# A change to a kernel

A Trainium2 kernel in raw Bass for eight cores. Each change is traced through the code before it is run; then its result is given, and at the end why.

## The inputs

From the reference program:

~~~python
kernel_name = 'mk_adaln_d1_jaxref_2048_075c8a'
~~~

The reference program's inputs, by name, type and shape, before any split over the cores:

~~~text
L0_attn_x: float32 [4, 2048, 2048]
L0_attn_wq: float32 [2048, 2048]
L0_attn_wk: float32 [2048, 2048]
L0_attn_wv: float32 [2048, 2048]
L0_attn_wo: float32 [2048, 2048]
L0_ffn_w1: float32 [8192, 2048]
L0_ffn_w2: float32 [8192, 2048]
L0_ffn_w3: float32 [2048, 8192]
L0_c: float32 [4, 2048]
L0_wmod: float32 [2048, 12288]
~~~

## The kernel

This version passes the check below. Parts that the changes do not touch are left out, as marked.

~~~python
import math
from contextlib import ExitStack
import numpy as np
import concourse.bass as bass
import concourse.mybir as mybir
from concourse.bass_utils import run_bass_kernel_spmd
F32 = mybir.dt.float32
BF16 = mybir.dt.bfloat16
AF = mybir.ActivationFunctionType
ALU = mybir.AluOpType
AX = mybir.AxisListType
B, T, D, NH, HD = 4, 2048, 2048, 16, 128
DFF = 8192
NKC = D // 128
NFC = DFF // 128
OWN = 1024
NTT = OWN // 128
SCALE_S = 1.0 / math.sqrt(HD)
MAGIC = 12582912.0
MODV = (2, 4, 3, 5)
TWO_PI = 2.0 * math.pi
CW1 = float(np.float32(TWO_PI))
# ... lines 23 to 25 left out
PI_HALF = float(np.float32(math.pi / 2))
PI_HALF_LO = float(np.float64(math.pi / 2) - np.float64(np.float32(math.pi / 2)))
PI_F = float(np.float32(math.pi))
NU = NH * NTT
# ... lines 30 to 56 left out
ITEMS = []
# ... lines 58 to 65 left out
INDEX = {it: n for n, it in enumerate(ITEMS)}
FREED = []
for n, it in enumerate(ITEMS):
    FREED.append(n // 2 + 1)
DONE = {it: n + 1 for it, n in INDEX.items()}
ROPE_ORDER = [n for n, it in enumerate(ITEMS) if it[0] in "KQ"]
ROPED = {ITEMS[n]: m for m, n in enumerate(ROPE_ORDER)}
PIECES = [("k", 0), ("q", 0)]
# ... lines 74 to 77 left out
PIECE = {pc: n for n, pc in enumerate(PIECES)}
def piece_item(n):
    kind, i = PIECES[n]
    return {"k": ("K", i, 3), "q": ("Q", i, 1), "m": ("M", i // 2, 0)}[kind]
def piece_done(n):
    return DONE[piece_item(n)]
UNIT_OF = {it: u for u in range(NU) for it in unit_items(u) if it}
PIECES_AT = {u: [n for n in range(5, len(PIECES))
                 if UNIT_OF.get(piece_item(n - 5), -1) + 1 == u] for u in range(NU)}
ABS_AT = [range(9 * u // 4, min(256, 9 * (u + 1) // 4)) for u in range(NU)]
ON_DVE = [n % 9 in (1, 4, 7) for n in range(256)]
ABS_CNT = [sum(1 for m in range(n + 1) if ON_DVE[m] == ON_DVE[n]) for n in range(256)]
NABS_D = sum(ON_DVE)
NABS = 256 - NABS_D
def build(nc):
    x_d = nc.dram_tensor("x", [T, D], F32, kind="ExternalInput").ap()
    cvec_d = nc.dram_tensor("cvec", [128, NKC], F32, kind="ExternalInput").ap()
    pos_d = nc.dram_tensor("pos", [1, T], F32, kind="ExternalInput").ap()
    wmc_d = nc.dram_tensor("wmc", [8, 128, NKC, 512], F32, kind="ExternalInput").ap()
    wmr_d = nc.dram_tensor("wmr", [D, 4 * D], F32, kind="ExternalInput").ap()
    wq_d = nc.dram_tensor("wq", [NH, 128, NKC, 128], F32, kind="ExternalInput").ap()
    wk_d = nc.dram_tensor("wk", [NH, 128, NKC, 128], F32, kind="ExternalInput").ap()
    wv_d = nc.dram_tensor("wv", [4, 128, NKC, 512], F32, kind="ExternalInput").ap()
    wo_d = nc.dram_tensor("wo", [4, 128, NKC, 512], F32, kind="ExternalInput").ap()
    w1_d = nc.dram_tensor("w1", [NFC, 128, NKC * 128], F32, kind="ExternalInput").ap()
    w2_d = nc.dram_tensor("w2", [NFC, 128, NKC * 128], F32, kind="ExternalInput").ap()
    w3_d = nc.dram_tensor("w3", [4 * 16, 128, 4 * 512], F32, kind="ExternalInput").ap()
    out_d = nc.dram_tensor("out", [OWN, D], F32, kind="ExternalOutput").ap()
    y_d = nc.dram_tensor("yspill", [NH, 128, OWN], BF16, kind="Internal").ap()
    x2_d = nc.dram_tensor("x2spill", [OWN, D], F32, kind="Internal").ap()
    row_d = nc.dram_tensor("modrow", [4, D], F32, kind="Internal").ap()
# ... lines 109 to 113 left out
    def sb(name, shape, dtype, kb):
        return nc.alloc_sbuf_tensor_at(name, shape, dtype, offset=base + int(kb * 1024)).ap()
    idf = sb("idf", [128, 128], F32, 0)
    onf = sb("onf", [128, 128], F32, 0.5)
    idb = sb("idb", [128, 128], BF16, 1)
    smat = sb("smat", [128, NKC * 32], BF16, 1.25)
    accw = sb("accw", [128, 384], F32, 2.25)
# ... lines 121 to 129 left out
    wss = sb("wss", [128, 4], F32, 4.34375)
    wsm = sb("wsm", [128, 4], F32, 4.375)
    rws = sb("rws", [128, 4], F32, 4.40625)
    tk = sb("tk", [128, 16], F32, 4.4375)
    d1c = sb("d1c", [128, 8], F32, 4.5)
    d2c = sb("d2c", [128, 8], F32, 4.53125)
# ... lines 136 to 173 left out
    hff = sb("hff", [128, NFC * OWN], BF16, 5)
    q12 = sb("q12", [128, NKC * OWN], BF16, 133)
    wld = sb("wld", [128, 4 * 1024], F32, 165)
    wld0 = sb("wld0", [128, 4 * 1024], F32, 113)
    sqacc = sb("sqacc", [128, 1024], F32, 181)
    tern = sb("tern", [128, 3 * 2048], BF16, 185)
    ubuf = sb("ubuf", [128, 1024], F32, 197)
    du1 = sb("du1", [128, 1024], F32, 201)
    mxb = sb("mxb", [128, 1024], BF16, 205)
    dgb = sb("dgb", [128, 1024], F32, 157)
    sbc = sb("sbc", [128, 1024], F32, 133)
    qt3 = [sb("qt3%d" % i, [128, 1024], F32, kb) for i, kb in enumerate((137, 153, 141, 181))]
    gbb = sb("gbb", [128, 2048], F32, 145)
    etmp = sb("etmp", [128, 2 * 512], F32, 153)
    xo = [sb("xoa%d" % i, [128, 512], F32, 157 + 2 * i) for i in range(4)]
    xo += [sb("xob%d" % i, [128, 512], F32, 197 + 2 * i) for i in range(4)]
    dg1 = [sb("dg1a", [128, 128], F32, 207), sb("dg1b", [128, 128], F32, 205)]
    assert base + int(207.5 * 1024) <= nc.sbuf_top
    PA = nc.alloc_psum_tensor("PA", [128, 2048], F32).ap()
    PB = nc.alloc_psum_tensor("PB", [128, 1024], F32).ap()
    PC = nc.alloc_psum_tensor("PC", [128, 1024], F32).ap()
    stack = ExitStack()
    def sem(name):
        return stack.enter_context(nc.semaphore(name))
    def sems(name, n):
        return [sem("%s%d" % (name, i)) for i in range(n)]
# ... lines 200 to 212 left out
    v_ws, v_ev, v_x2 = sem("v_ws"), sem("v_ev"), sem("v_x2")
# ... lines 214 to 216 left out
    v_t, v_tern, v_u1, v_h, v_mx = sem("v_t"), sem("v_tern"), sem("v_u1"), sem("v_h"), sem("v_mx")
    v_bd, v_qt, v_q3, v_acc, v_out = sem("v_bd"), sem("v_qt"), sem("v_q3"), sem("v_acc"), sem("v_out")
# ... lines 219 to 221 left out
    a_abs, a_std2, a_qs, a_sq2 = sem("a_abs"), sem("a_std2"), sem("a_qs"), sem("a_sq2")
    a_rt, a_qm, a_q12, a_mg, a_su, a_sqh, a_bd = (
        sem("a_rt"), sem("a_qm"), sem("a_q12"), sem("a_mg"), sem("a_su"), sem("a_sqh"), sem("a_bd"))
    p_sq, p_init = sem("p_sq"), sem("p_init")
    pe_mod, pe_ln, pe_g, pe_s, pe_t = (
        sem("pe_mod"), sem("pe_ln"), sem("pe_g"), sem("pe_s"), sem("pe_t"))
    pe_ws, pe_wo, pe_qt, pe_du, pe_f, pe_bd = (
        sem("pe_ws"), sem("pe_wo"), sem("pe_qt"), sem("pe_du"), sem("pe_f"), sem("pe_bd"))
    pe_f2, pe_acc = sem("pe_f2"), sem("pe_acc")
    def part(t, i, n):
        return t[:, i * n:(i + 1) * n]
    G = [part(PC, 0, 512), part(PC, 1, 512)]
    TB = [part(PB, 0, 512).bitcast(BF16), part(PB, 1, 512).bitcast(BF16)]
    LNB = [part(PA, i, 512).bitcast(BF16) for i in range(4)] + TB
# ... lines 236 to 238 left out
    U1 = [PA[:, 0:1024], PB[:, :]]
    U2 = [PA[:, 1024:2048], PC[:, :]]
    ACC = [part(PA, i, 512) for i in range(4)] + [part(PB, i, 512) for i in range(2)] + G
# ... lines 242 to 245 left out
    LAST_PROJ = DONE[("Q", 15, 1)]
    mxt, amx, ainv, s3, dd, ms, rs3, m3 = [part(tok8, i, 8) for i in range(8)]
    def freed_for(items):
        need = [0, 0]
        for it in items:
            n = INDEX[it]
            need[n % 2] = max(need[n % 2], FREED[n])
        return need
    def chunk(n):
        return flat[n // 128][(n % 128) * 131072:(n % 128 + 1) * 131072].rearrange(
            "(p n) -> p n", p=128)
    def ring_of(tau, hf):
        if tau >= 128:
            return 380 + 2 * (tau - 128) + hf
        return 3 * tau + hf - 4 if tau >= 2 else tau
    def weights(tau, hf):
        return part(wld0, 2 * tau + hf, 1024) if tau < 2 else part(wld, ring_of(tau, hf) % 4, 1024)
    RING = [(tau, 2) for tau in range(2)]
    RING += [(tau, hf) for tau in range(2, 128) for hf in range(3)]
    RING += [(tau, hf) for tau in range(128, 192) for hf in range(2)]
    def sync_program(e):
# ... lines 267 to 281 left out
        def load_abs(n):
            e.dma_start(out=part(absr, n % 4, 1024), in_=chunk(n)).then_inc(abs_ld[n % 4], 16)
# ... lines 284 to 323 left out
        for tt in range(NTT):
# ... lines 325 to 338 left out
        def slot_free(n):
            m = n - 4
            if m < 0:
                e.wait_ge(v_h2, 2 * NTT)
            elif RING[m][1] == 2:
                e.wait_ge(a_abs, NABS + RING[m][0] + 1)
            else:
                e.wait_ge(v_t, 2 * RING[m][0] + RING[m][1] + 1)
        def load_tile(tau):
            src = (w1_d, w2_d)[tau % 2][tau // 2] if tau < 128 else w3_d[tau - 128]
            for hf in range(2 if tau >= 2 else 0):
                n = ring_of(tau, hf)
                slot_free(n)
                e.dma_start(out=part(wld, n % 4, 1024),
                            in_=part(src, hf, 1024)).then_inc(w_ld[n % 4], 16)
            if tau < 128:
                n = ring_of(tau, 2)
                slot_free(n)
                e.dma_start(out=part(wld, n % 4, 1024),
                            in_=chunk(256 + tau)).then_inc(w_ld[n % 4], 16)
        for tau in range(128):
            load_tile(tau)
        def load_x2(m):
            dgq, tt = m // 8, m % 8
            e.dma_start(out=xo[tt][:, :],
                        in_=x2_d[tt * 128:(tt + 1) * 128, dgq * 512:(dgq + 1) * 512]).then_inc(
                x2_ld[tt], 16)
        def store_out(m):
            dgq, tt = m // 8, m % 8
            e.wait_ge(v_out, m + 1)
            e.dma_start(out=out_d[tt * 128:(tt + 1) * 128, dgq * 512:(dgq + 1) * 512],
                        in_=xo[tt][:, :]).then_inc(out_st[tt], 16)
        for j in range(64):
            load_tile(128 + j)
            if j == 4:
                e.wait_ge(pe_f, 256)
                e.wait_ge(row_st, 64 * 4)
                e.dma_start(out=gbb[:, :],
                            in_=row_d[3:4, :].broadcast_to((128, D))).then_inc(gb_ld, 16)
                e.wait_ge(pe_bd, 3)
                e.wait_ge(x2_st[0], 16 * 4)
                e.wait_ge(x2_st[1], 16 * 4)
                for m in range(8):
                    load_x2(m)
            if j % 16 == 4 and j > 16:
                for tt in range(8):
# ... lines 385 to 388 left out
        for tt in range(8):
            store_out(24 + tt)
        for tt in range(8):
            e.wait_ge(out_st[tt], 16 * 4)
    def gpsimd_program(e):
        def load_mod(m):
            if m >= 4:
                e.wait_ge(pe_mod, m - 3)
            e.dma_start(out=part(mring, m % 4, NKC * 512),
                        in_=wmc_d[m].rearrange("p k n -> p (k n)")).then_inc(mod_ld[m % 4], 16)
        def load_piece(n):
            kind, i = PIECES[n]
            if n >= 5:
                e.wait_ge(pe_g, piece_done(n - 5))
            if kind == "m":
                v, kc = MODV[i // 16] - 2, i % 16
                src = wmr_d[kc * 128:(kc + 1) * 128, v * D:(v + 1) * D]
            else:
                src = (wk_d if kind == "k" else wq_d)[i].rearrange("p k n -> p (k n)")
            e.dma_start(out=part(wrg, n % 5, 2048), in_=src).then_inc(wr_ld[n % 5], 16)
        def load_wv(g, q):
            if g:
                e.wait_ge(pe_g, DONE[("V", g - 1, 15)])
            e.dma_start(out=part(wvb, q, 2048),
                        in_=wv_d[g][:, 4 * q:4 * q + 4, :].rearrange("p k n -> p (k n)")).then_inc(
                wv_ld[q], 16)
        def load_wo(c, q):
            e.dma_start(out=part(wob[c], q, 2048),
                        in_=wo_d[c][:, 4 * q:4 * q + 4, :].rearrange("p k n -> p (k n)")).then_inc(
                wo_ld[c], 16)
        def rotate(kind, h, t):
# ... lines 420 to 436 left out
            e.tensor_tensor(out=dst[0:64, cs], in0=src[0:64, :], in1=rt2[:, :],
                            op=ALU.add).then_inc(p_kq)
        for m in range(7):
            load_mod(m)
# ... lines 441 to 464 left out
            for it in unit_items(u):
                if it and it[0] in "KQ":
                    rotate(*it)
        e.wait_ge(a_qs, NTT)
        e.memset(sqacc[:, :], 0.0).then_inc(p_init)
        e.wait_ge(p_init, 1)
        for f in range(NFC):
            e.wait_ge(a_sqh, f + 1)
            if f:
                e.wait_ge(p_sq, f)
            e.tensor_tensor(out=sqacc[:, :], in0=sqacc[:, :], in1=ubuf[:, :],
                            op=ALU.add).then_inc(p_sq)
    def vector_program(e):
        e.memset(cst[:, 0:1], 1e-5)
        e.memset(cst[:, 1:2], 1e-6)
        e.memset(cst[:, 2:3], MAGIC)
        e.memset(cst[:, 3:4], -MAGIC)
        e.memset(tab[:, 3:4], 10000.0)
        e.memset(onf[:, :], 1.0).then_inc(v_const)
        hl2 = hl.rearrange("p (k t) -> p k t", t=2)
        e.wait_ge(a_silu, 1)
# ... lines 486 to 489 left out
        e.tensor_copy(out=smat.rearrange("p (k t) -> p k t", t=32),
                      in_=hl2[:, :, 0:1].broadcast_to((128, NKC, 32))).then_inc(v_hl)
        e.wait_ge(ld_small, 80)
        e.tensor_copy(out=idb[:, :], in_=idf[:, :]).then_inc(v_hl)
        e.wait_ge(a_rope, 6)
        for q in range(4):
# ... lines 496 to 501 left out
            e.tensor_scalar(out=rn[:, :], in0=ra[:, :], scalar1=R2PI, scalar2=MAGIC,
                            op0=ALU.mult, op1=ALU.add).then_inc(v_rope)
            e.wait_ge(v_rope, n + 2)
            e.tensor_scalar_add(out=rn[:, :], in0=rn[:, :], scalar1=-MAGIC).then_inc(v_rope)
# ... lines 506 to 508 left out
            e.scalar_tensor_tensor(out=rr[:, :], in0=rn[:, :], scalar=-CW1, in1=ra[:, :],
                                   op0=ALU.mult, op1=ALU.add).then_inc(v_rope)
            for i, cw in enumerate((CW2, CW3)):
                e.wait_ge(v_rope, n + 4 + i)
                e.scalar_tensor_tensor(out=rr[:, :], in0=rn[:, :], scalar=-cw, in1=rr[:, :],
                                       op0=ALU.mult, op1=ALU.add).then_inc(v_rope)
            e.wait_ge(v_rope, n + 6)
            if tb == 0:
# ... lines 517 to 519 left out
            else:
                e.tensor_scalar(out=ra[:, :], in0=rr[:, :], scalar1=-PI_F, scalar2=CW1,
                                op0=ALU.is_lt, op1=ALU.mult).then_inc(v_rope)
                e.wait_ge(v_rope, n + 7)
                e.tensor_tensor(out=rr[:, :], in0=rr[:, :], in1=ra[:, :], op=ALU.add).then_inc(v_rope)
            e.wait_ge(v_rope, n + 8)
            e.tensor_scalar(out=ra[:, :], in0=rr[:, :], scalar1=PI_F, scalar2=-CW1,
                            op0=ALU.is_gt, op1=ALU.mult).then_inc(v_rope)
            e.wait_ge(v_rope, n + 9)
            e.tensor_tensor(out=rr[:, :], in0=rr[:, :], in1=ra[:, :], op=ALU.add).then_inc(v_rope)
            e.wait_ge(v_rope, n + 10)
            e.tensor_scalar(out=rr[:, :], in0=rr[:, :], scalar1=-PI_F, scalar2=PI_F,
                            op0=ALU.max, op1=ALU.min).then_inc(v_rope)
        def ln_evict(m):
            tg, kp = m // 8, m % 8
            e.wait_ge(pe_ln, m + 1)
            for kc in (2 * kp, 2 * kp + 1):
                e.tensor_scalar(out=h_sb[:, kc * T + tg * 512:kc * T + (tg + 1) * 512],
                                in0=part(LNB[m % 6], kc % 2, 512), scalar1=modc[:, kc:kc + 1],
                                scalar2=modc[:, 16 + kc:17 + kc], op0=ALU.mult,
                                op1=ALU.add).then_inc(v_ln)
        def ln_stats(t):
            q = t % 4
            if t >= 4 and t % 2 == 0:
                e.wait_ge(v_ag, t - 2)
            e.wait_ge(x_ld[q], 16 * (t // 4 + 1))
            for c in range(4):
                i = e.bn_stats(out=st4[:, q * 24 + c * 6:q * 24 + (c + 1) * 6],
                               in_=xrg[:, q * 2048 + c * 512:q * 2048 + (c + 1) * 512])
            i.then_inc(v_bn)
        def ln_means(p):
            if p >= 2:
                e.wait_ge(v_rs, 2 * p - 2)
                e.wait_ge(a_std, p - 1)
            e.wait_ge(v_bn, 2 * p + 2)
            for q in (2 * p % 4, 2 * p % 4 + 1):
                e.bn_aggr(out=mv4[:, 2 * q:2 * q + 2], in_=part(st4, q, 24)).then_inc(v_ag)
        def ln_scales(p):
            q = 2 * p % 4
            e.wait_ge(a_std, p + 1)
            if p >= 2:
                e.wait_ge(v_xh, 2 * p - 2)
            e.reciprocal(out=ln4[:, 4 + q:6 + q], in_=ln4[:, q:q + 2]).then_inc(v_rs)
            e.wait_ge(v_rs, 2 * p + 1)
            e.scalar_tensor_tensor(out=ln4[:, 8 + q:10 + q],
                                   in0=mv4.rearrange("p (q t) -> p q t", t=2)[:, q:q + 2, 0],
                                   scalar=-1.0, in1=ln4[:, 4 + q:6 + q], op0=ALU.mult,
                                   op1=ALU.mult).then_inc(v_rs)
            e.wait_ge(v_rs, 2 * p + 2)
        def ln_apply(t):
            q = t % 4
            if t >= 6:
                e.wait_ge(pe_ln, 8 * ((t - 6) // 4 + 1))
            e.tensor_scalar(out=xh[t % 6], in0=part(xrg, q, 2048), scalar1=ln4[:, 4 + q:5 + q],
                            scalar2=ln4[:, 8 + q:9 + q], op0=ALU.mult, op1=ALU.add).then_inc(v_xh)
        def ln_pair(p):
            ln_stats(2 * p)
            ln_stats(2 * p + 1)
            ln_means(p)
            ln_scales(p)
            ln_apply(2 * p)
            ln_apply(2 * p + 1)
# ... lines 582 to 629 left out
        def unit_evict(it):
            if it and it[0] == "M":
                add_row(it[1])
        def copy_t(u):
            for hf in range(2):
                e.wait_ge(pe_t, 2 * u + hf + 1)
                e.tensor_copy(out=ptr4[:, 8 * hf:8 * hf + 8, u % 4 * 128:(u % 4 + 1) * 128],
                              in_=TB[hf].rearrange("p (k s) -> p k s", k=8)).then_inc(v_tc)
        def abs_sum(n):
            e.wait_ge(abs_ld[n % 4], 16 * (n // 4 + 1))
            e.tensor_reduce(out=accw[:, n:n + 1], in_=part(absr, n % 4, 1024), axis=AX.X,
                            op=ALU.add, apply_absolute_value=True).then_inc(v_abs)
# ... lines 642 to 667 left out
        def residual(tt, c):
            xt = part(xres, tt % 2, 2048)
            if c == 0:
                e.wait_ge(xr_ld[tt % 2], 16 * (tt // 2 + 1))
            e.wait_ge(pe_wo, 4 * tt + 2 * c + 2)
            if tt or c:
                e.wait_ge(v_x2, 2 * tt + c)
            e.tensor_tensor(out=atmp[:, :], in0=part(PA, c, 1024), in1=part(gab, c, 1024),
                            op=ALU.mult).then_inc(v_ev)
            e.wait_ge(v_ev, 2 * tt + c + 1)
            e.tensor_tensor(out=part(xt, c, 1024), in0=part(xt, c, 1024), in1=atmp[:, :],
                            op=ALU.add).then_inc(v_x2)
        def modulate(tt):
            h2 = h2b[tt % 2][:, :]
            if tt == 0:
                e.wait_ge(cs_ld, 32)
            if tt >= 2:
                e.wait_ge(a_qs, tt - 1)
            e.wait_ge(a_mean, tt + 1)
            e.scalar_tensor_tensor(out=h2, in0=part(xres, tt % 2, 2048), scalar=mv[:, 0:1],
                                   in1=cbb[:, :], op0=ALU.add, op1=ALU.mult).then_inc(v_h2)
            e.wait_ge(a_std2, tt + 1)
            e.reciprocal(out=mv[:, 3:4], in_=mv[:, 2:3]).then_inc(v_rs2)
            e.wait_ge(v_rs2, tt + 1)
            e.wait_ge(v_h2, 2 * tt + 1)
            e.scalar_tensor_tensor(out=h2, in0=h2, scalar=mv[:, 3:4], in1=sbb[:, :],
                                   op0=ALU.mult, op1=ALU.add).then_inc(v_h2)
            e.wait_ge(v_h2, 2 * tt + 2)
            if tt:
                e.wait_ge(v_tk, 6 * tt)
            e.tensor_reduce(out=tk[:, 1:2], in_=h2, axis=AX.X, op=ALU.max,
                            apply_absolute_value=True).then_inc(v_mx2)
        def token_scale(tt):
            n = 6 * tt
            if tt == 0:
                e.wait_ge(pe_ws, 1)
                e.tensor_scalar(out=wsm[:, 0:2], in0=G[0][:, 0:2], scalar1=1.0 / (DFF * D),
                                scalar2=1e-5, op0=ALU.mult, op1=ALU.max).then_inc(v_ws)
                e.wait_ge(v_ws, 2)
                e.reciprocal(out=rws[:, 0:2], in_=wsm[:, 0:2]).then_inc(v_ws)
            e.wait_ge(a_rt, tt + 1)
            e.reciprocal(out=tk[:, 3:4], in_=tk[:, 2:3]).then_inc(v_tk)
            e.wait_ge(v_mx2, tt + 1)
            e.wait_ge(v_tk, n + 1)
            e.tensor_scalar(out=tk[:, 4:5], in0=tk[:, 1:2], scalar1=tk[:, 3:4], scalar2=1e-5,
                            op0=ALU.mult, op1=ALU.max).then_inc(v_tk)
            e.wait_ge(v_tk, n + 2)
            e.reciprocal(out=tk[:, 5:6], in_=tk[:, 4:5]).then_inc(v_tk)
            if tt:
                e.wait_ge(a_qm, tt)
# ... lines 718 to 729 left out
        def put_du(tt):
            e.wait_ge(pe_du, tt + 1)
            e.tensor_copy(out=part(du1, tt, 128), in_=G[1][:, 0:128]).then_inc(v_du)
        e.wait_ge(ga_ld, 16)
        for tt in range(NTT + 1):
# ... lines 735 to 739 left out
            if tt >= 2:
                put_du(tt - 2)
            if tt < NTT:
                modulate(tt)
        def make_tern(tau):
            if 3 <= tau < 131:
                e.wait_ge(pe_f, 2 * (tau - 3) + (2 if tau > 3 else 3))
            elif tau >= 131 and tau % 16 == 2:
                e.wait_ge(pe_acc, 8 * ((tau - 131) // 16 + 1))
            elif tau >= 131:
                e.wait_ge(pe_f2, 15 * ((tau - 131) // 16) + (tau - 131) % 16 + 1)
            tn = part(tern, tau % 3, 2048)
            for hf in range(2):
                e.wait_ge(a_mg, 2 * tau + hf + 1)
                e.tensor_scalar(out=part(tn, hf, 1024), in0=weights(tau, hf),
                                scalar1=MAGIC, scalar2=-1.0, op0=ALU.subtract,
                                op1=ALU.max).then_inc(v_t)
            e.wait_ge(v_t, 2 * tau + 2)
            e.tensor_scalar_min(out=tn, in0=tn, scalar1=1.0).then_inc(v_tern)
        def gate_mult(f):
            e.wait_ge(pe_f, 4 * f + 4)
            e.wait_ge(a_su, f + 1)
            e.tensor_tensor(out=part(hff, f, OWN), in0=ubuf[:, :], in1=U2[f % 2],
                            op=ALU.mult).then_inc(v_h)
            e.wait_ge(v_h, f + 1)
            if f:
                e.wait_ge(v_mx, 2 * f)
                e.tensor_tensor(out=mxb[:, :], in0=mxb[:, :], in1=part(hff, f, OWN),
                                op=ALU.max).then_inc(v_mx)
            else:
                e.tensor_copy(out=mxb[:, :], in_=part(hff, 0, OWN)).then_inc(v_mx)
            e.wait_ge(v_mx, 2 * f + 1)
            e.scalar_tensor_tensor(out=mxb[:, :], in0=part(hff, f, OWN), scalar=-1.0,
                                   in1=mxb[:, :], op0=ALU.mult, op1=ALU.max).then_inc(v_mx)
        e.wait_ge(a_qs, NTT - 1)
        make_tern(0)
        make_tern(1)
        put_du(NTT - 1)
        e.wait_ge(v_du, NTT)
        for f in range(NFC):
            if f:
                gate_mult(f - 1)
            if f == NFC - 1:
                e.wait_ge(a_abs, NABS + 128)
                e.tensor_reduce(out=wss[:, 2:3], in_=accw[:, 256:384], axis=AX.X,
                                op=ALU.add).then_inc(v_ws)
                e.wait_ge(pe_ws, 2)
                e.tensor_scalar(out=wsm[:, 2:3], in0=PA[:, 0:1], scalar1=1.0 / (DFF * D),
                                scalar2=1e-5, op0=ALU.mult, op1=ALU.max).then_inc(v_ws)
                e.wait_ge(v_ws, 5)
                e.reciprocal(out=rws[:, 2:3], in_=wsm[:, 2:3]).then_inc(v_ws)
            if f < NFC - 1:
                make_tern(2 * f + 2)
            e.wait_ge(pe_f, 4 * f + 2 if f else 3)
            if f:
                e.wait_ge(p_sq, f)
            e.tensor_tensor(out=ubuf[:, :], in0=U1[f % 2], in1=du1[:, :],
                            op=ALU.mult).then_inc(v_u1)
            make_tern(2 * f + 3 if f < NFC - 1 else 128)
        gate_mult(NFC - 1)
        e.wait_ge(pe_bd, 1)
        e.tensor_reduce(out=mxt, in_=PA[:, 0:512].bitcast(BF16).rearrange("p (t n) -> p t n", t=8),
                        axis=AX.X, op=ALU.max, apply_absolute_value=True).then_inc(v_bd)
        e.wait_ge(v_bd, 1)
        e.tensor_tensor(out=mxt, in0=mxt, in1=d2c[:, :], op=ALU.mult).then_inc(v_bd)
        e.wait_ge(v_bd, 2)
        e.tensor_scalar_max(out=amx, in0=mxt, scalar1=1e-8).then_inc(v_bd)
        e.wait_ge(v_bd, 3)
        e.reciprocal(out=ainv, in_=amx).then_inc(v_bd)
        e.wait_ge(v_bd, 4)
        e.scalar_tensor_tensor(out=s3, in0=ainv, scalar=127.0, in1=d2c[:, :], op0=ALU.mult,
                               op1=ALU.mult).then_inc(v_bd)
        e.wait_ge(v_bd, 5)
        e.tensor_tensor(out=dgb.rearrange("p (t n) -> p t n", t=8),
                        in0=idf.unsqueeze(1).broadcast_to((128, 8, 128)),
                        in1=s3.unsqueeze(2).broadcast_to((128, 8, 128)), op=ALU.mult).then_inc(v_bd)
        make_tern(129)
        e.wait_ge(pe_bd, 2)
        e.tensor_copy(out=sbc[:, :], in_=PA[:, 1024:2048]).then_inc(v_bd)
        e.wait_ge(v_bd, 7)
        def quant3(k3):
            if k3 == 3:
                e.wait_ge(pe_bd, 3)
            elif k3 % 2 and k3 >= 4:
                e.wait_ge(a_q3, k3 // 2 - 1)
            e.tensor_tensor(out=qt3[k3 % 4][:, :], in0=part(hff, k3, OWN), in1=sbc[:, :],
                            op=ALU.mult).then_inc(v_qt)
            if k3 % 2 == 0:
                e.wait_ge(v_qt, k3 + 1)
                e.tensor_scalar(out=part(hff, k3, OWN), in0=qt3[k3 % 4][:, :], scalar1=MAGIC,
                                scalar2=MAGIC, op0=ALU.add, op1=ALU.subtract).then_inc(v_q3)
        def out_scale():
            e.tensor_tensor(out=dd, in0=d2c[:, :], in1=d2c[:, :], op=ALU.mult).then_inc(v_bd)
            e.wait_ge(pe_bd, 3)
            e.wait_ge(v_bd, 8)
            e.scalar_tensor_tensor(out=ms, in0=PB[:, 0:8], scalar=1.0 / DFF, in1=dd, op0=ALU.mult,
                                   op1=ALU.mult).then_inc(v_bd)
        def out_scale2():
            e.wait_ge(a_bd, 1)
            e.reciprocal(out=rs3, in_=ms).then_inc(v_bd)
            e.wait_ge(v_bd, 10)
            e.tensor_tensor(out=m3, in0=mxt, in1=rs3, op=ALU.mult).then_inc(v_bd)
            e.wait_ge(v_bd, 11)
            e.tensor_scalar(out=m3, in0=m3, scalar1=1e-5, scalar2=1.0 / 127.0, op0=ALU.max,
                            op1=ALU.mult).then_inc(v_bd)
            e.wait_ge(v_bd, 12)
            e.tensor_scalar_mul(out=m3, in0=m3, scalar1=wsm[:, 2:3]).then_inc(v_bd)
            e.wait_ge(v_bd, 13)
            e.wait_ge(gb_ld, 16)
        def finish(m):
            dgq, tt = m // 8, m % 8
            if m == 0:
                e.wait_ge(a_q3, NFC // 2)
            e.wait_ge(pe_acc, m + 1)
            e.scalar_tensor_tensor(out=part(etmp, m % 2, 512), in0=ACC[tt], scalar=m3[:, tt:tt + 1],
                                   in1=part(gbb, dgq, 512), op0=ALU.mult,
                                   op1=ALU.mult).then_inc(v_acc)
            e.wait_ge(x2_ld[tt], 16 * (dgq + 1))
            e.wait_ge(v_acc, m + 1)
            e.tensor_tensor(out=xo[tt][:, :], in0=xo[tt][:, :], in1=part(etmp, m % 2, 512),
                            op=ALU.add).then_inc(v_out)
        for j in range(64):
            if j < 16:
# ... lines 863 to 873 left out
    def scalar_program(e):
        e.wait_ge(v_const, 1)
        e.activation(out=tab[:, 4:5], in_=tab[:, 3:4], func=AF.Ln).then_inc(a_rope)
        e.wait_ge(ld_small, 80)
        e.wait_ge(a_rope, 1)
# ... lines 879 to 881 left out
        e.wait_ge(a_rope, 3)
        e.activation(out=tab[:, 6:7], in_=tab[:, 5:6], func=AF.Exp, scale=-1.0 / 64.0).then_inc(a_rope)
        e.activation(out=tab[:, 7:8], in_=tab[:, 7:8], func=AF.Exp, scale=-1.0 / 64.0).then_inc(a_rope)
        e.wait_ge(a_rope, 5)
        e.activation(out=tab[:, 7:8], in_=tab[:, 7:8], func=AF.Identity,
                     scale=tab[:, 2:3]).then_inc(a_rope)
        e.activation(out=cvec[:, NKC:2 * NKC], in_=cvec[:, 0:NKC], func=AF.Silu).then_inc(a_silu)
        for q in range(4):
            e.wait_ge(v_rope, 11 * q + 11)
            e.activation(out=(cosT, sinT)[q % 2][:, (q // 2) * 1024:(q // 2 + 1) * 1024],
                         in_=rr[:, :], func=AF.Sin).then_inc(a_rope)
        def ln_std(p):
            q = 2 * p % 4
            e.wait_ge(v_ag, 2 * p + 2)
            if p >= 2:
                e.wait_ge(v_rs, 2 * p - 2)
            e.activation(out=ln4[:, q:q + 2],
                         in_=mv4.rearrange("p (q t) -> p q t", t=2)[:, q:q + 2, 1],
                         func=AF.Sqrt, bias=cst[:, 0:1]).then_inc(a_std)
        def ln_evict(m):
            tg, kp = m // 8, m % 8
            e.wait_ge(pe_ln, m + 1)
            for kc in (2 * kp, 2 * kp + 1):
                e.activation(out=h_sb[:, kc * T + tg * 512:kc * T + (tg + 1) * 512],
                             in_=part(LNB[m % 6], kc % 2, 512), func=AF.Identity,
                             scale=modc[:, kc:kc + 1], bias=modc[:, 16 + kc:17 + kc]).then_inc(a_ln)
# ... lines 908 to 949 left out
        def abs_sum(n, buf, ld, cnt):
            e.wait_ge(ld, cnt)
            e.activation(out=buf, in_=buf, func=AF.Abs, accum_out=accw[:, n:n + 1]).then_inc(a_abs)
# ... lines 953 to 987 left out
        def square2(tt):
            e.wait_ge(v_h2, 2 * tt + 2)
            if tt >= 2:
                e.wait_ge(pe_qt, 2 * tt - 2)
            e.activation(out=qtb[tt % 2][:, :], in_=h2b[tt % 2][:, :], func=AF.Square,
                         accum_out=tk[:, 7:8]).then_inc(a_sq2)
            e.wait_ge(a_sq2, tt + 1)
            e.activation(out=tk[:, 2:3], in_=tk[:, 7:8], func=AF.Sqrt, scale=1.0 / D,
                         bias=cst[:, 1:2]).then_inc(a_rt)
        def quantise(tt):
            e.wait_ge(v_tk, 6 * tt + 4)
            e.activation(out=h2b[tt % 2][:, :], in_=h2b[tt % 2][:, :], func=AF.Identity,
                         scale=tk[:, 6:7], bias=cst[:, 2:3]).then_inc(a_qm)
            e.wait_ge(a_qm, tt + 1)
            e.activation(out=qtb[tt % 2][:, :], in_=h2b[tt % 2][:, :], func=AF.Identity,
                         bias=cst[:, 3:4]).then_inc(a_qs)
        def copy_q(tt):
            for hf in range(2):
                e.wait_ge(pe_qt, 2 * tt + hf + 1)
                e.activation(out=q123[:, 8 * hf:8 * hf + 8, tt * 128:(tt + 1) * 128],
                             in_=TB[hf].rearrange("p (k s) -> p k s", k=8),
                             func=AF.Identity).then_inc(a_q12)
        def round_w(tau):
            col = tau % 2 if tau < 128 else 2
            if tau == 0:
                e.wait_ge(v_ws, 3)
            elif tau == 128:
                e.wait_ge(v_ws, 6)
            if tau < 2:
                e.wait_ge(w0_ld[tau], 32)
            for hf in range(2):
                n = ring_of(tau, hf)
                if tau >= 2:
                    e.wait_ge(w_ld[n % 4], 16 * (n // 4 + 1))
                e.activation(out=weights(tau, hf), in_=weights(tau, hf), func=AF.Identity,
                             scale=rws[:, col:col + 1], bias=cst[:, 2:3]).then_inc(a_mg)
            if 2 <= tau < 128:
                sum_w3(tau)
        def sum_w3(tau):
            n = ring_of(tau, 2)
            abs_sum(256 + tau, part(wld, n % 4, 1024), w_ld[n % 4], 16 * (n // 4 + 1))
        def square_h(f):
            e.wait_ge(v_h, f + 1)
            e.activation(out=ubuf[:, :], in_=part(hff, f, OWN), func=AF.Square).then_inc(a_sqh)
        for tt in range(NTT + 1):
            if tt == NTT - 1:
# ... lines 1034 to 1040 left out
                copy_q(tt - 2)
            if tt < NTT:
                square2(tt)
        copy_q(NTT - 1)
        sum_w3(0)
        sum_w3(1)
        for f in range(NFC):
            if f:
                square_h(f - 1)
            if f < NFC - 1:
                round_w(2 * f + 2)
            e.wait_ge(v_u1, f + 1)
            e.activation(out=ubuf[:, :], in_=ubuf[:, :], func=AF.Silu).then_inc(a_su)
            round_w(2 * f + 3 if f < NFC - 1 else 128)
        square_h(NFC - 1)
        round_w(129)
        for j in range(62):
            round_w(130 + j)
            if j < 16:
                for k3 in (4 * j + 1, 4 * j + 3):
                    e.wait_ge(v_qt, k3 + 1)
                    e.activation(out=qt3[k3 % 4][:, :], in_=qt3[k3 % 4][:, :], func=AF.Identity,
                                 bias=cst[:, 2:3]).then_inc(a_m3)
                    e.wait_ge(a_m3, k3 // 2 + 1)
                    e.activation(out=part(hff, k3, OWN), in_=qt3[k3 % 4][:, :], func=AF.Identity,
                                 bias=cst[:, 3:4]).then_inc(a_q3)
            if j == 1:
                e.wait_ge(v_bd, 9)
                e.activation(out=ms, in_=ms, func=AF.Sqrt, bias=cst[:, 1:2]).then_inc(a_bd)
    def tensor_program(e):
        e.wait_ge(v_hl, 4)
        for m in range(8):
            e.wait_ge(mod_ld[m % 4], 16 * (m // 4 + 1))
            for nt in range(4):
# ... lines 1075 to 1095 left out
        def bank_wait(n):
            if n >= 2:
                e.wait_ge(g_free[n % 2], FREED[n - 2])
# ... lines 1099 to 1130 left out
        def mod_rows(i):
            n = INDEX[("M", i, 0)]
            bank_wait(n)
            for r in range(2):
                pc = PIECE[("m", 2 * i + r)]
                kc = (2 * i + r) % 16
                e.wait_ge(wr_ld[pc % 5], 16 * (pc // 5 + 1))
                for j in range(4):
                    ins = e.matmul(G[n % 2][32 * j:32 * j + 32, :], part(smat, kc, 32),
                                   part(part(wrg, pc % 5, 2048), j, 512),
                                   start=(r == 0), stop=(r == 1))
            ins.then_inc(pe_g)
        def item(it):
            if it is None:
                return
            if it[0] == "AV":
                weigh_values(it[1])
            elif it[0] == "M":
                mod_rows(it[1])
            else:
                project(*it)
        def scores(u):
            h, i = u // 8, u % 8
            if i == 0:
                e.wait_ge(p_kq, 6 * (h + 1))
            if u:
                e.wait_ge(a_exp, u)
            for kb in range(4):
                ins = e.matmul(part(PA, kb, 512), part(part(qsb, h % 2, OWN), i, 128),
                               part(part(ksb, h % 2, T), kb, 512), start=True, stop=True)
            ins.then_inc(pe_s)
        def transpose_p(u):
            e.wait_ge(v_norm, u + 1)
            for hf in range(2):
                if u:
                    e.wait_ge(v_tc, 2 * u - 1 + hf)
                for j in range(8):
                    i = e.matmul(part(TB[hf], j, 128), part(part(pex, u % 2, 2048), 8 * hf + j, 128),
                                 idb[:, :], is_transpose=True)
                i.then_inc(pe_t)
# ... lines 1171 to 1189 left out
        def transpose_q(tt):
            e.wait_ge(a_qs, tt + 1)
            for hf in range(2):
                if tt:
                    e.wait_ge(a_q12, 2 * tt - 1 + hf)
                for j in range(8):
                    i = e.matmul(part(TB[hf], j, 128), part(qtb[tt % 2], 8 * hf + j, 128),
                                 idb[:, :], is_transpose=True)
                i.then_inc(pe_qt)
            e.wait_ge(v_dg, tt + 1)
            if tt:
                e.wait_ge(v_du, tt)
            e.matmul(G[1][:, 0:128], onf[:, :], dg1[tt % 2][:, :], start=True, stop=True).then_inc(pe_du)
        e.wait_ge(y_ld, 48)
        for b, cnt in enumerate(freed_for([("AV", p, 0) for p in range(60, 64)])):
            e.wait_ge(g_free[b], cnt)
        e.wait_ge(a_exp, NU)
        for tt in range(NTT):
            for c in range(4):
# ... lines 1209 to 1217 left out
                if tt == 0 and c == 1:
                    e.wait_ge(v_ws, 1)
                    e.matmul(G[0][:, 0:2], onf[:, :], wss[:, 0:2], start=True,
                             stop=True).then_inc(pe_ws)
                if tt >= 2 and c == 3:
                    transpose_q(tt - 2)
        transpose_q(NTT - 2)
        def product(f, w, us, th):
            tn = part(tern, (2 * f + w) % 3, 2048)
            for kc in range(NKC):
                i = e.matmul(part(us[f % 2], th, 512), part(tn, kc, 128),
                             q12[:, kc * OWN + th * 512:kc * OWN + (th + 1) * 512],
                             start=(kc == 0), stop=(kc == NKC - 1))
            i.then_inc(pe_f)
        e.wait_ge(a_q12, 8)
        e.wait_ge(v_ev, 16)
        for w, us in enumerate((U1, U2)):
            e.wait_ge(v_tern, w + 1)
            product(0, w, us, 0)
        transpose_q(NTT - 1)
        e.wait_ge(a_q12, 16)
        e.wait_ge(v_du, NTT)
        for f in range(NFC):
            for w, us in enumerate((U1, U2)):
                e.wait_ge(v_tern, 2 * f + w + 1)
                if f >= 2:
                    e.wait_ge((v_u1, v_h)[w], f - 1)
                for th in range(0 if f else 1, 2):
                    product(f, w, us, th)
                if f == NFC - 1 and w == 0:
                    e.wait_ge(v_h, NFC - 1)
                    e.wait_ge(v_ws, 4)
                    e.matmul(PA[:, 0:1], onf[:, :], wss[:, 2:3], start=True,
                             stop=True).then_inc(pe_ws)
        e.wait_ge(v_mx, 2 * NFC)
        e.wait_ge(v_ws, 5)
        for tt in range(8):
            i = e.matmul(part(PA[:, 0:512].bitcast(BF16), tt, 128), part(mxb, tt, 128), idb[:, :],
                         is_transpose=True)
        i.then_inc(pe_bd)
        e.wait_ge(v_bd, 6)
        for c in range(2):
            i = e.matmul(part(PA, 2 + c, 512), onf[:, :], part(dgb, c, 512), start=True, stop=True)
        i.then_inc(pe_bd)
        e.wait_ge(p_sq, NFC)
        for tt in range(8):
            i = e.matmul(PB[:, tt:tt + 1], part(sqacc, tt, 128), onf[:, 0:1], start=True, stop=True)
        i.then_inc(pe_bd)
        e.wait_ge(v_bd, 9)
        for j in range(64):
            dgq, g = j // 16, j % 16
            e.wait_ge(v_tern, 128 + j + 1)
            tn = part(tern, (128 + j) % 3, 2048)
            if dgq == 0:
                for k in range(4):
# ... lines 1273 to 1298 left out
def _host_prep(inputs, b, half):
    x = np.asarray(inputs["L0_attn_x"][b])
    own = half * OWN
    pos = (np.arange(T) + own) % T
    c = np.asarray(inputs["L0_c"][b])
    return {"x": np.ascontiguousarray(x[pos]).astype(np.float32),
            "cvec": np.ascontiguousarray(c.reshape(NKC, 128).T).astype(np.float32),
            "pos": pos.astype(np.float32).reshape(1, T)}
def _til(w, no, ni):
    return np.ascontiguousarray(
        np.asarray(w).reshape(no // 128, 128, ni // 128, 128).transpose(0, 3, 2, 1)
    ).astype(np.float32)
def _wide(w):
    return np.ascontiguousarray(
        np.asarray(w).T.reshape(NKC, 128, 4, 512).transpose(2, 1, 0, 3)).astype(np.float32)
# ... lines 1314 to 1336 left out
    for core in range(8):
# ... lines 1338 to 1343 left out
    for core in range(8):
# ... lines 1345 to 1349 left out
~~~

## The check

Each version is built for the chip and then run in the instruction-level simulator with its race detector on. The run must end, and the outputs must be finite and agree with the reference within bounds. A version can fail by a data race, a semaphore race, a deadlock, NaN or inf, wrong values, a read of memory that it has not written, or a refusal by the build. The simulator fills memory that was never written with NaN and refuses most reads of bytes that still belong to an earlier tile. The race detector takes semaphore waits and drains, with what follows from them, as order. Queue order serves between TensorE's matmuls and transposes, except in the row-tile case below; on another engine it does not order a compute instruction's write after an earlier compute instruction's read, whatever the distance. It also counts as data races, when nothing orders them, two engines on one PSUM bank and 32-partition quadrant, reads included; two matmuls from different row tiles of one tiling mode into one bank and quadrant; and two Pool instructions in which different Q7 cores both read or both write the same 16 partitions, the cores being counted from each operand's start partition. A wait on an engine's compute instruction covers its earlier compute instructions. Most reads of SBUF or PSUM bytes last written under another tensor's name are refused, padding included.

## Change 1, to the kernel above

~~~diff
--- before.py
+++ after.py
@@ -180,7 +180,7 @@
     ubuf = sb("ubuf", [128, 1024], F32, 197)
     du1 = sb("du1", [128, 1024], F32, 201)
     mxb = sb("mxb", [128, 1024], BF16, 205)
-    dgb = sb("dgb", [128, 1024], F32, 157)
+    dgb = sb("dgb", [128, 1024], F32, 201)
     sbc = sb("sbc", [128, 1024], F32, 133)
     qt3 = [sb("qt3%d" % i, [128, 1024], F32, kb) for i, kb in enumerate((137, 153, 141, 181))]
     gbb = sb("gbb", [128, 2048], F32, 145)
@@ -375,7 +375,7 @@
                 e.wait_ge(row_st, 64 * 4)
                 e.dma_start(out=gbb[:, :],
                             in_=row_d[3:4, :].broadcast_to((128, D))).then_inc(gb_ld, 16)
-                e.wait_ge(pe_bd, 3)
+                e.wait_ge(pe_bd, 5)
                 e.wait_ge(x2_st[0], 16 * 4)
                 e.wait_ge(x2_st[1], 16 * 4)
                 for m in range(8):
@@ -468,12 +468,17 @@
         e.wait_ge(a_qs, NTT)
         e.memset(sqacc[:, :], 0.0).then_inc(p_init)
         e.wait_ge(p_init, 1)
-        for f in range(NFC):
+        for f in range(NFC - 1):
             e.wait_ge(a_sqh, f + 1)
             if f:
                 e.wait_ge(p_sq, f)
             e.tensor_tensor(out=sqacc[:, :], in0=sqacc[:, :], in1=ubuf[:, :],
                             op=ALU.add).then_inc(p_sq)
+        e.wait_ge(p_sq, NFC - 1)
+        for th in range(2):
+            e.wait_ge(a_sqh, NFC + th)
+            e.tensor_tensor(out=part(sqacc, th, 512), in0=part(sqacc, th, 512),
+                            in1=part(ubuf, th, 512), op=ALU.add).then_inc(p_sq)
     def vector_program(e):
         e.memset(cst[:, 0:1], 1e-5)
         e.memset(cst[:, 1:2], 1e-6)
@@ -743,7 +748,7 @@
                 modulate(tt)
         def make_tern(tau):
             if 3 <= tau < 131:
-                e.wait_ge(pe_f, 2 * (tau - 3) + (2 if tau > 3 else 3))
+                e.wait_ge(pe_f, 2 * (tau - 3) + (3 if tau in (3, 129) else 2))
             elif tau >= 131 and tau % 16 == 2:
                 e.wait_ge(pe_acc, 8 * ((tau - 131) // 16 + 1))
             elif tau >= 131:
@@ -776,50 +781,82 @@
         make_tern(1)
         put_du(NTT - 1)
         e.wait_ge(v_du, NTT)
-        for f in range(NFC):
+        for f in range(NFC - 1):
             if f:
                 gate_mult(f - 1)
-            if f == NFC - 1:
-                e.wait_ge(a_abs, NABS + 128)
-                e.tensor_reduce(out=wss[:, 2:3], in_=accw[:, 256:384], axis=AX.X,
-                                op=ALU.add).then_inc(v_ws)
-                e.wait_ge(pe_ws, 2)
-                e.tensor_scalar(out=wsm[:, 2:3], in0=PA[:, 0:1], scalar1=1.0 / (DFF * D),
-                                scalar2=1e-5, op0=ALU.mult, op1=ALU.max).then_inc(v_ws)
-                e.wait_ge(v_ws, 5)
-                e.reciprocal(out=rws[:, 2:3], in_=wsm[:, 2:3]).then_inc(v_ws)
-            if f < NFC - 1:
-                make_tern(2 * f + 2)
+            make_tern(2 * f + 2)
             e.wait_ge(pe_f, 4 * f + 2 if f else 3)
             if f:
                 e.wait_ge(p_sq, f)
             e.tensor_tensor(out=ubuf[:, :], in0=U1[f % 2], in1=du1[:, :],
                             op=ALU.mult).then_inc(v_u1)
-            make_tern(2 * f + 3 if f < NFC - 1 else 128)
-        gate_mult(NFC - 1)
-        e.wait_ge(pe_bd, 1)
-        e.tensor_reduce(out=mxt, in_=PA[:, 0:512].bitcast(BF16).rearrange("p (t n) -> p t n", t=8),
-                        axis=AX.X, op=ALU.max, apply_absolute_value=True).then_inc(v_bd)
-        e.wait_ge(v_bd, 1)
-        e.tensor_tensor(out=mxt, in0=mxt, in1=d2c[:, :], op=ALU.mult).then_inc(v_bd)
-        e.wait_ge(v_bd, 2)
-        e.tensor_scalar_max(out=amx, in0=mxt, scalar1=1e-8).then_inc(v_bd)
-        e.wait_ge(v_bd, 3)
-        e.reciprocal(out=ainv, in_=amx).then_inc(v_bd)
-        e.wait_ge(v_bd, 4)
-        e.scalar_tensor_tensor(out=s3, in0=ainv, scalar=127.0, in1=d2c[:, :], op0=ALU.mult,
-                               op1=ALU.mult).then_inc(v_bd)
-        e.wait_ge(v_bd, 5)
-        e.tensor_tensor(out=dgb.rearrange("p (t n) -> p t n", t=8),
-                        in0=idf.unsqueeze(1).broadcast_to((128, 8, 128)),
-                        in1=s3.unsqueeze(2).broadcast_to((128, 8, 128)), op=ALU.mult).then_inc(v_bd)
+            make_tern(2 * f + 3)
+        gate_mult(NFC - 2)
+        e.wait_ge(a_abs, NABS + 128)
+        e.tensor_reduce(out=wss[:, 2:3], in_=accw[:, 256:384], axis=AX.X,
+                        op=ALU.add).then_inc(v_ws)
+        e.wait_ge(pe_ws, 2)
+        e.tensor_scalar(out=wsm[:, 2:3], in0=PA[:, 0:1], scalar1=1.0 / (DFF * D),
+                        scalar2=1e-5, op0=ALU.mult, op1=ALU.max).then_inc(v_ws)
+        e.wait_ge(v_ws, 5)
+        e.reciprocal(out=rws[:, 2:3], in_=wsm[:, 2:3]).then_inc(v_ws)
+        def last_u1(th):
+            e.wait_ge(pe_f, 4 * NFC - 3 + 2 * th)
+            if th == 0:
+                e.wait_ge(p_sq, NFC - 1)
+            e.tensor_tensor(out=part(ubuf, th, 512), in0=part(PB, th, 512), in1=part(du1, th, 512),
+                            op=ALU.mult).then_inc(v_u1)
+        def last_gate(th):
+            hl_ = hff[:, (NFC - 1) * OWN + th * 512:(NFC - 1) * OWN + (th + 1) * 512]
+            e.wait_ge(pe_f, 4 * NFC - 2 + 2 * th)
+            e.wait_ge(a_su, NFC + th)
+            e.tensor_tensor(out=hl_, in0=part(ubuf, th, 512), in1=part(PC, th, 512),
+                            op=ALU.mult).then_inc(v_h)
+            e.wait_ge(v_h, NFC + th)
+            e.wait_ge(v_mx, 2 * (NFC - 1 + th))
+            e.tensor_tensor(out=part(mxb, th, 512), in0=part(mxb, th, 512), in1=hl_,
+                            op=ALU.max).then_inc(v_mx)
+            e.wait_ge(v_mx, 2 * (NFC - 1 + th) + 1)
+            e.scalar_tensor_tensor(out=part(mxb, th, 512), in0=hl_, scalar=-1.0,
+                                   in1=part(mxb, th, 512), op0=ALU.mult,
+                                   op1=ALU.max).then_inc(v_mx)
+        def row_scale(th):
+            n, c = 7 * th, slice(4 * th, 4 * th + 4)
+            e.wait_ge(pe_bd, 2 * th + 1)
+            e.tensor_reduce(out=mxt[:, c], in_=part(PA, th, 512).bitcast(BF16)[:, 0:512].rearrange(
+                "p (t n) -> p t n", t=4), axis=AX.X, op=ALU.max,
+                apply_absolute_value=True).then_inc(v_bd)
+            e.wait_ge(v_bd, n + 1)
+            e.tensor_tensor(out=mxt[:, c], in0=mxt[:, c], in1=d2c[:, c], op=ALU.mult).then_inc(v_bd)
+            e.wait_ge(v_bd, n + 2)
+            e.tensor_scalar_max(out=amx[:, c], in0=mxt[:, c], scalar1=1e-8).then_inc(v_bd)
+            e.wait_ge(v_bd, n + 3)
+            e.reciprocal(out=ainv[:, c], in_=amx[:, c]).then_inc(v_bd)
+            e.wait_ge(v_bd, n + 4)
+            e.scalar_tensor_tensor(out=s3[:, c], in0=ainv[:, c], scalar=127.0, in1=d2c[:, c],
+                                   op0=ALU.mult, op1=ALU.mult).then_inc(v_bd)
+            e.wait_ge(v_bd, n + 5)
+            e.tensor_tensor(out=part(dgb, th, 512).rearrange("p (t n) -> p t n", t=4),
+                            in0=idf.unsqueeze(1).broadcast_to((128, 4, 128)),
+                            in1=s3[:, c].unsqueeze(2).broadcast_to((128, 4, 128)),
+                            op=ALU.mult).then_inc(v_bd)
+        def scale_rows(th):
+            e.wait_ge(pe_bd, 2 * th + 2)
+            e.tensor_copy(out=part(sbc, th, 512), in_=part(PA, 2 + th, 512)).then_inc(v_bd)
+        last_u1(0)
+        last_gate(0)
+        make_tern(128)
+        last_u1(1)
+        row_scale(0)
+        last_gate(1)
+        scale_rows(0)
+        row_scale(1)
         make_tern(129)
-        e.wait_ge(pe_bd, 2)
-        e.tensor_copy(out=sbc[:, :], in_=PA[:, 1024:2048]).then_inc(v_bd)
-        e.wait_ge(v_bd, 7)
+        scale_rows(1)
+        e.wait_ge(v_bd, 14)
         def quant3(k3):
             if k3 == 3:
-                e.wait_ge(pe_bd, 3)
+                e.wait_ge(pe_bd, 5)
             elif k3 % 2 and k3 >= 4:
                 e.wait_ge(a_q3, k3 // 2 - 1)
             e.tensor_tensor(out=qt3[k3 % 4][:, :], in0=part(hff, k3, OWN), in1=sbc[:, :],
@@ -830,21 +867,21 @@
                                 scalar2=MAGIC, op0=ALU.add, op1=ALU.subtract).then_inc(v_q3)
         def out_scale():
             e.tensor_tensor(out=dd, in0=d2c[:, :], in1=d2c[:, :], op=ALU.mult).then_inc(v_bd)
-            e.wait_ge(pe_bd, 3)
-            e.wait_ge(v_bd, 8)
+            e.wait_ge(pe_bd, 5)
+            e.wait_ge(v_bd, 15)
             e.scalar_tensor_tensor(out=ms, in0=PB[:, 0:8], scalar=1.0 / DFF, in1=dd, op0=ALU.mult,
                                    op1=ALU.mult).then_inc(v_bd)
         def out_scale2():
             e.wait_ge(a_bd, 1)
             e.reciprocal(out=rs3, in_=ms).then_inc(v_bd)
-            e.wait_ge(v_bd, 10)
+            e.wait_ge(v_bd, 17)
             e.tensor_tensor(out=m3, in0=mxt, in1=rs3, op=ALU.mult).then_inc(v_bd)
-            e.wait_ge(v_bd, 11)
+            e.wait_ge(v_bd, 18)
             e.tensor_scalar(out=m3, in0=m3, scalar1=1e-5, scalar2=1.0 / 127.0, op0=ALU.max,
                             op1=ALU.mult).then_inc(v_bd)
-            e.wait_ge(v_bd, 12)
+            e.wait_ge(v_bd, 19)
             e.tensor_scalar_mul(out=m3, in0=m3, scalar1=wsm[:, 2:3]).then_inc(v_bd)
-            e.wait_ge(v_bd, 13)
+            e.wait_ge(v_bd, 20)
             e.wait_ge(gb_ld, 16)
         def finish(m):
             dgq, tt = m // 8, m % 8
@@ -1044,15 +1081,28 @@
         copy_q(NTT - 1)
         sum_w3(0)
         sum_w3(1)
-        for f in range(NFC):
+        def last_silu(th):
+            e.wait_ge(v_u1, NFC + th)
+            e.activation(out=part(ubuf, th, 512), in_=part(ubuf, th, 512),
+                         func=AF.Silu).then_inc(a_su)
+        def last_square(th):
+            e.wait_ge(v_h, NFC + th)
+            e.activation(out=part(ubuf, th, 512),
+                         in_=hff[:, (NFC - 1) * OWN + th * 512:(NFC - 1) * OWN + (th + 1) * 512],
+                         func=AF.Square).then_inc(a_sqh)
+        for f in range(NFC - 1):
             if f:
                 square_h(f - 1)
-            if f < NFC - 1:
-                round_w(2 * f + 2)
+            round_w(2 * f + 2)
             e.wait_ge(v_u1, f + 1)
             e.activation(out=ubuf[:, :], in_=ubuf[:, :], func=AF.Silu).then_inc(a_su)
-            round_w(2 * f + 3 if f < NFC - 1 else 128)
-        square_h(NFC - 1)
+            round_w(2 * f + 3)
+        square_h(NFC - 2)
+        last_silu(0)
+        round_w(128)
+        last_square(0)
+        last_silu(1)
+        last_square(1)
         round_w(129)
         for j in range(62):
             round_w(130 + j)
@@ -1065,7 +1115,7 @@
                     e.activation(out=part(hff, k3, OWN), in_=qt3[k3 % 4][:, :], func=AF.Identity,
                                  bias=cst[:, 3:4]).then_inc(a_q3)
             if j == 1:
-                e.wait_ge(v_bd, 9)
+                e.wait_ge(v_bd, 16)
                 e.activation(out=ms, in_=ms, func=AF.Sqrt, bias=cst[:, 1:2]).then_inc(a_bd)
     def tensor_program(e):
         e.wait_ge(v_hl, 4)
@@ -1237,33 +1287,44 @@
         transpose_q(NTT - 1)
         e.wait_ge(a_q12, 16)
         e.wait_ge(v_du, NTT)
-        for f in range(NFC):
+        for f in range(NFC - 1):
             for w, us in enumerate((U1, U2)):
                 e.wait_ge(v_tern, 2 * f + w + 1)
                 if f >= 2:
                     e.wait_ge((v_u1, v_h)[w], f - 1)
                 for th in range(0 if f else 1, 2):
                     product(f, w, us, th)
-                if f == NFC - 1 and w == 0:
-                    e.wait_ge(v_h, NFC - 1)
-                    e.wait_ge(v_ws, 4)
-                    e.matmul(PA[:, 0:1], onf[:, :], wss[:, 2:3], start=True,
-                             stop=True).then_inc(pe_ws)
-        e.wait_ge(v_mx, 2 * NFC)
+        def max_rows(th):
+            e.wait_ge(v_mx, 2 * (NFC + th))
+            for tt in range(4):
+                i = e.matmul(part(part(PA, th, 512).bitcast(BF16), tt, 128),
+                             part(mxb, 4 * th + tt, 128), idb[:, :], is_transpose=True)
+            i.then_inc(pe_bd)
+        def spread_scale(th):
+            e.wait_ge(v_bd, 7 * th + 6)
+            e.matmul(part(PA, 2 + th, 512), onf[:, :], part(dgb, th, 512), start=True,
+                     stop=True).then_inc(pe_bd)
+        e.wait_ge(v_tern, 2 * NFC - 1)
+        e.wait_ge(v_u1, NFC - 2)
+        product(NFC - 1, 0, U1, 0)
+        e.wait_ge(v_tern, 2 * NFC)
+        e.wait_ge(v_h, NFC - 2)
+        product(NFC - 1, 1, U2, 0)
+        e.wait_ge(v_h, NFC - 1)
+        e.wait_ge(v_ws, 4)
+        e.matmul(PA[:, 0:1], onf[:, :], wss[:, 2:3], start=True, stop=True).then_inc(pe_ws)
+        product(NFC - 1, 0, U1, 1)
         e.wait_ge(v_ws, 5)
-        for tt in range(8):
-            i = e.matmul(part(PA[:, 0:512].bitcast(BF16), tt, 128), part(mxb, tt, 128), idb[:, :],
-                         is_transpose=True)
-        i.then_inc(pe_bd)
-        e.wait_ge(v_bd, 6)
-        for c in range(2):
-            i = e.matmul(part(PA, 2 + c, 512), onf[:, :], part(dgb, c, 512), start=True, stop=True)
-        i.then_inc(pe_bd)
-        e.wait_ge(p_sq, NFC)
+        max_rows(0)
+        product(NFC - 1, 1, U2, 1)
+        spread_scale(0)
+        max_rows(1)
+        spread_scale(1)
+        e.wait_ge(p_sq, NFC + 1)
         for tt in range(8):
             i = e.matmul(PB[:, tt:tt + 1], part(sqacc, tt, 128), onf[:, 0:1], start=True, stop=True)
         i.then_inc(pe_bd)
-        e.wait_ge(v_bd, 9)
+        e.wait_ge(v_bd, 16)
         for j in range(64):
             dgq, g = j // 16, j % 16
             e.wait_ge(v_tern, 128 + j + 1)
~~~

### Trace

1. The hunks, in order.
- `dgb` moves from 157 to 201 KiB, onto `du1` (201 to 205).
- Sync: the `load_x2` gate becomes `pe_bd` 5.
- Pool: the sqacc loop stops at f = 62, then two half adds wait for `a_sqh` 64 and 65.
- `make_tern`: tau 129 uses +3.
- DVE: f = 63 becomes `last_u1`, `last_gate`, `row_scale` and `scale_rows` by halves. They touch ubuf, PB, PC, du1, hff, mxb, PA, tok8, d2c, idf, dgb and sbc.
- `quant3`, `out_scale` and `out_scale2`: new `pe_bd` and `v_bd` numbers.
- ACT: `last_silu` and `last_square` by halves, and the sqrt waits for `v_bd` 16.
- PE: f = 63 is reordered, with `max_rows`, `spread_scale`, and waits `p_sq` 65 and `v_bd` 16.

2. dgb on du1. Half 0 of dgb (201 to 203) covers du1 half 0, whose last reader is `last_u1(0)`. Could the `row_scale(0)` write overtake that read, since DVE queue order does not cover it? `last_gate(0)` waits `a_su` 64, and `last_silu(0)` waited for `v_u1` 64, which is `last_u1(0)` complete. Half 1 is read by `last_u1(1)` (`v_u1` 65) and written in `row_scale(1)`. In between, `last_gate(1)` waits `a_su` 65, which follows `v_u1` 65. Both are ordered. `row_scale(0)` comes after `last_u1(1)`, and it writes only `part(dgb, 0, 512)`, disjoint from du1 half 1. PE reads each half of dgb only after `v_bd` 6 or 13, so the bytes are under dgb's name.

3. xo and the `pe_bd` gate. PE increments are `max_rows(0)` 1, `spread_scale(0)` 2, `max_rows(1)` 3, `spread_scale(1)` 4, column sums 5. xo[6] and xo[7] sit at 201 and 203, over dgb; 5 follows both spread reads. xo[4] and xo[5] sit at 197 and 199, over ubuf. Its last reader is Pool's second half add, `p_sq` 65, and PE waits `p_sq` NFC + 1 = 65 before the sums. xo[0..3] (157 to 165) lie on q12, whose last product precedes them. The gate closes all of these.

4. Pool. f = 0..62 gives `p_sq` 63. `e.wait_ge(p_sq, NFC - 1)` covers the in-place chain. The half adds touch disjoint columns with the same cores on the same partitions, and bring `p_sq` to 64 and 65. `a_sqh`: `square_h(0..62)` gives 63, `last_square(0)` 64, `last_square(1)` 65. These match.

5. pe_f order. Before f = 63 the count is 252. PE now issues U1 half 0 (253), U2 half 0 (254), U1 half 1 (255), U2 half 1 (256). `last_u1(th)` waits 4*64-3+2*th = 253, 255; `last_gate(th)` waits 254, 256. All match.
Tern slots: tau 126 in slot 0, 127 in slot 1. tau 128 takes slot 2 from tau 125 (f = 62, w = 1), wait 2*125+2 = 252, correct. tau 129 takes slot 0 from 126, whose last product is now 255; the wait is 252+3 = 255. tau 130 waits 256. tau 3 still waits 3 and tau 4 waits 4.

6. PSUM in the tail. U1[1] is PB, U2[1] is PC. U1 half 0 overwrites PB after `v_u1` 62 (the f = 61 read). U2 half 0 overwrites PC after `v_h` 62 (gate 61). While `last_u1(0)` reads PB bank 0, can PE be in that bank? Its later products go to PC bank 0, PB bank 1 and PC bank 1; the column sums into PB bank 0 come after `p_sq` 65, which follows every DVE read of PB. `last_gate(0)` reads PC bank 0 while PE has PB bank 1.
PA[:, 0:1] is written after `v_h` 63, which follows gate 62 and the f = 62 read of U1[0]. DVE reads it to give `v_ws` 5, and PE waits 5 before `max_rows(0)` enters bank 0. `max_rows(1)` uses bank 1, last read at f = 62. The spreads use banks 2 and 3, last read by gate 62. `scale_rows(0)` reads bank 2 while PE may write bank 1. No bank is shared.

7. ubuf by halves. `last_u1(0)` writes after `p_sq` 63, Pool's read of f = 62, and half 1 is also free then. `last_silu(th)` waits `v_u1` 64+th, the gate waits `a_su` 64+th, `last_square(th)` waits `v_h` 64+th, and Pool waits `a_sqh`. Counts: 63 increments each of `v_u1`, `a_su` and `v_h`, then two more. Each hand-over is waited.

8. mxb. `gate_mult(62)` leaves `v_mx` 126. `last_gate(0)` waits 126, then 127, and ends at 128; `last_gate(1)` waits 128, 129 and ends at 130. `max_rows(th)` waits 2*(64+th) = 128, 130. PE reads columns 0:512 for th 0 while DVE writes 512:1024, so they are disjoint.

9. v_bd. `row_scale(0)` gives 1 to 6 with inner waits 1 to 5, `scale_rows(0)` 7, `row_scale(1)` 8 to 13 with inner waits 8 to 12, `scale_rows(1)` 14. `dd` is 15, `ms` 16, `rs3` 17, then m3 18, 19, 20. Every renumbered wait agrees, and ACT's sqrt waits 16. PE's wait at 16 also protects PB[:, 0:8] and PA bank 3 before ACC writes.

10. sbc against q12. sbc half 0 (133 to 135) is q12 kc 0, which the last product reads at th = 1. Does `scale_rows(0)` come too early? It waits `pe_bd` 2, from `spread_scale(0)`, issued after that product; the Trainium skill's TensorE page says matmuls complete in program order. Half 1 waits `pe_bd` 4. qt3[3] and sqacc share 181: `quant3(3)` waits `pe_bd` 5, after the sums. gbb still waits `pe_f` 256, the last q12 read.

11. Deadlock walk.
- DVE: gate 62 needs `pe_f` 252. Its reduce gives `v_ws` 4, PE answers `pe_ws` 2, DVE reaches `v_ws` 6.
- PE issued 253 and 254 before that and 255 after it. `last_u1(0)` needs 253, ACT silu follows, `last_gate(0)` needs 254.
- `make_tern(128)` needs `a_mg` 258. ACT runs `round_w(128)` right after `last_silu(0)`, needing `v_ws` 6 and ring entries 380 and 381, whose slots need `a_abs` NABS+127 and `v_t` 255, both past.
- PE `max_rows(0)` needs `v_mx` 128, from before `last_u1(1)`, and then issues 256. `row_scale(0)` needs `pe_bd` 1. `last_gate(1)` needs 256 and `a_su` 65; ACT passes `last_square(0)` with `v_h` 64.
- `spread_scale(0)` needs `v_bd` 6, `max_rows(1)` 130, `row_scale(1)` `pe_bd` 3. `make_tern(129)` needs `round_w(129)`, behind `last_square(1)`, `v_h` 65, given. `spread_scale(1)` needs 13, given before it.
No cycle appears.

12. Values and operands. `max_rows` puts token tiles 4*th+tt into bank th as 1 KiB of bf16, and `row_scale` reads exactly [:, 0:512] as four groups into `mxt[:, 4*th:4*th+4]`. The transposes write aligned pairs of bf16. Each spread sums diagonal dgb columns into matching sbc columns. Each DVE tensor op has at most one PSUM input, all start at partition 0, and Pool touches SBUF only. Each transpose output fits its bank.

13. Left out: the DVE loop body after `for j in range(64)` and part of the PE output loop. The diff does not alter them; nothing printed conflicts.

14. No fault was found. The riskiest access is dgb over live du1. It is closed by `e.wait_ge(a_su, NFC + th)` in `last_gate`, which carries each `last_u1` read ahead of the corresponding half's write. The next riskiest, the tern slot of tau 129, is closed by its +3. The forecast is a pass, with remaining doubt in the unseen loop bodies.

Verdict before the run: it passes the check (chance of passing: 91 in 100).

### Result

The version passed the check. It also gave the right result on a Trainium2 chip.

## Why change 1 passed

A near version failed with a data race:

~~~text
RaceCondition: Single-core race (core 0)
WRITE(dgb_116) without proper synchronization with prior op READ(q12_108) which is PE instruction #11915, but this WRITE is only synchronized with PE instructions through #11902.
Prior Instruction I-24554 :  PE Matmult out=[dt.float32@PC_set+512:[[1024, 128], [1, 512]]] in=[dt.bfloat16@q12_108_set+12800:[[16384, 128], [1, 512]], dt.bfloat16@tern_112_set+3584:[[6144, 128], [1, 128]]] start_tensor_calc=False stop_tensor_calc=False tile_size=(128, 128) tile_position=(0, 0) 
[cut]
~~~

From that version to this one:

~~~diff
--- before.py
+++ after.py
@@ -181,5 +181,5 @@
     du1 = sb("du1", [128, 1024], F32, 201)
     mxb = sb("mxb", [128, 1024], BF16, 205)
-    dgb = sb("dgb", [128, 1024], F32, 157)
+    dgb = sb("dgb", [128, 1024], F32, 201)
     sbc = sb("sbc", [128, 1024], F32, 133)
     qt3 = [sb("qt3%d" % i, [128, 1024], F32, kb) for i, kb in enumerate((137, 153, 141, 181))]
~~~

The riskiest place is the first write of `dgb`, half 0, in `row_scale(0)`. It waits only for `pe_bd` 1, the increment of `max_rows(0)`, and PE issues `product(NFC - 1, 1, U2, 1)` after that. `dgb` must therefore not lie on anything this product still reads.

The near version left `dgb` at 157, which is 24 KiB into `q12`, so half 0 covered elements 12288 to 13311, all of kc 12. The message names a PE read at `q12_108_set+12800` (kc 12, th 1) with output at `PC_set+512` and weights at `tern_112_set+3584` (slot 1, kc 12). That is this product, at f = 63. The DVE write was ordered with PE only through #11902, before read #11915.

At 201 `dgb` lies on `du1`. Its last readers are `last_u1(0)` and `last_u1(1)`, and `e.wait_ge(a_su, NFC + th)` in `last_gate` comes before the write of each half. ACT increments `a_su` only after `v_u1` 64 + th.

The rule is the check's: a wait orders only what its increment follows. In the kernel before the change `dgb` at 157 was protected because `pe_bd` 1 came after every product.

The trace in hindsight. Step 2 decided it: both `du1` halves are read before `dgb` overwrites them, through `a_su` 64 and 65. Step 10 made the matching test for `sbc` on `q12`, with `pe_bd` 2 after the last product. The recounts agree: `pe_f` 253 to 256, `v_bd` 1 to 20, `v_mx` 126 to 130, `pe_bd` 1 to 5, `p_sq` 65. The trace did not say why `dgb` had to leave `q12`; the near version's run shows it. Step 13 left the unseen loop bodies open, and the pass settles that doubt for the simulator and for the run made on the chip.

To carry over. When a tail is split into halves so that a buffer is written while matmuls are still being issued, find which matmul the writer's wait covers, and compare the buffer's bytes with the operands of every later one.
